# A change to a kernel

A Trainium2 kernel in raw Bass. Each change is traced through the code before it is run; then its result is given, and at the end why.

## The inputs

From the reference program:

~~~python
kernel_name = 'mk_vit_tower_d1_tok_img768_r4_a4e7ed'
~~~

The reference program's inputs, by name, type and shape:

~~~text
x: float32 [16, 3, 64, 64]
L0_tok_W0: float32 [64, 48]
L0_tok_b0: float32 [64]
L0_tok_W1: float32 [64, 192]
L0_tok_b1: float32 [64]
L0_tok_W2: float32 [64, 768]
L0_tok_b2: float32 [64]
L0_tok_Wf: float32 [192, 192]
L0_tok_bf: float32 [192]
L0_tok_idx0: int32 [4096]
L0_tok_idx1: int32 [1024]
L0_tok_idx2: int32 [256]
L0_attn_w_qkv: float32 [192, 576]
L0_attn_w_out: float32 [192, 192]
L0_attn_b_out: float32 [192]
L0_attn_ln_g: float32 [192]
L0_attn_ln_b: float32 [192]
L0_ffn_Wr: float32 [16, 192]
L0_ffn_W1: float32 [16, 192, 768]
L0_ffn_b1: float32 [16, 768]
L0_ffn_W2: float32 [16, 768, 192]
L0_ffn_b2: float32 [16, 192]
~~~

## The kernel

This version passes the check below. Parts that the changes do not touch are left out, as marked.

~~~python
import concourse.bass as bass
from concourse import mybir
from contextlib import ExitStack
def vit_tower(nc, x0, x1, x2, w0t, w1t, w2t, b012, wft, bf, idx0, idx1, idx2, w_qkv, w_out, b_out, ln_g, ln_b,
              wrt, ew1, eb1, ew2, eb2, c_ident, c_tri, c_interp1, c_interp2, c_iota, out):
    fp32, bf16, i32 = mybir.dt.float32, mybir.dt.bfloat16, mybir.dt.int32
    ALU, ACT, AX = mybir.AluOpType, mybir.ActivationFunctionType, mybir.AxisListType
    ds = bass.ds
    P = 128
    B, T, E = out.shape
    TT = T // P
    NT = B * TT
    GP = 16
    C0, C1, C2 = (a.shape[1] // B for a in (x0, x1, x2))
    T1, T2 = idx1.shape[0] // GP, idx2.shape[0] // GP
    EM = w0t.shape[1]
    KH = E // 2
    HD, HEADS = 16, E // 16
    U, HU = 4, HEADS // 4
    HH = HEADS // 2
    NPART = 3
    QPART, KPART = (0, 1, 2, 0, 1, 0), (0, 0, 0, 1, 1, 2)
    KS = len(QPART) * HD
    KM = KS + NPART
    NX1, NX2 = GP * C1 // KH, GP * C2 // KH
    NE, _, FF = ew1.shape
    FC = FF // P
    TOPK = 2
    PAIRS = TOPK * NT
    NTILE = PAIRS + NE - 1
    CG = 8
    EPS = 1e-5
    SCALE = 1.0 / HD ** 0.5
    x2_d = nc.dram_tensor("x2_rows", ((NT + 1) * P, E), fp32).ap()
    g1_d = nc.dram_tensor("level1_patches", (idx1.shape[0], x1.shape[1]), fp32).ap()
    g2_d = nc.dram_tensor("level2_patches", (idx2.shape[0], x2.shape[1]), fp32).ap()
    qk_d = nc.dram_tensor("qk_parts", (2, 2, NPART, E, T), bf16).ap()
    acc_d = nc.dram_tensor("acc_rows", (NT * P + P, E), fp32).ap()
    ctx = ExitStack()
    with ctx:
        def sb(name, shape, dt=fp32):
            return ctx.enter_context(nc.sbuf_tensor(name, shape, dt))
        def ps(name, shape):
            return ctx.enter_context(nc.psum_tensor(name, shape, fp32))
        def sem(name):
            return ctx.enter_context(nc.semaphore(name))
# ... lines 47 to 73 left out
        n_shared, n_pixels = 17800, 5840
        shared = sb("shared", [P, n_shared])
        pixels = sb("pixels", [P, n_pixels])
        def carve(memory, size):
            at = [0]
            def part(shape, dt=fp32):
                n = 1
                for d in shape[1:]:
                    n *= d
                if dt == bf16:
                    n //= 2
                a = memory[0:shape[0], at[0]:at[0] + n]
                at[0] += n
                assert at[0] <= size
                if dt != fp32:
                    a = a.bitcast(dt)
                names = "abcd"[:len(shape) - 1]
                if len(shape) == 2:
                    return a
                return a.rearrange(f"p ({' '.join(names)}) -> p {' '.join(names)}",
                                   **dict(zip(names[1:], shape[2:])))
            return part
# ... lines 96 to 106 left out
        hr = sb("hr", [P, NT, E])
# ... lines 108 to 126 left out
        on = sb("on", [P, TT, HEADS, HD])
# ... lines 128 to 140 left out
        xrow = sb("xrow", [P, NT, E])
# ... lines 142 to 144 left out
        padrow = sb("padrow", [P, E])
        tokid_i = sb("tokid_i", [P, NT], i32)
        padid_i = sb("padid_i", [P, 1], i32)
        late = carve(shared, n_shared)
        onehot = carve(pixels, n_pixels)
        iota = sb("iota", [P, P])
        r_mx = late([P, NT])
        r_ls = late([P, NT, NE])
        r_p = late([P, NT, NE])
        r_sum = late([P, NT])
        r_gates = late([P, TOPK, NT])
        r_gate = [r_gates[:, k, :] for k in range(2)]
# ... lines 157 to 160 left out
        r_cnt = late([P, NT, NE], bf16)
# ... lines 162 to 173 left out
        r_id = late([P, TOPK, NT])
        r_pad = late([P, 1])
        oh_lo = [onehot([P, CG, P]) for p in range(2)]
        oh_hi = [onehot([P, CG, NTILE]) for p in range(2)]
        oh_v = [onehot([P, CG, 2, NTILE]) for p in range(2)]
        r_emp = late([P, NTILE])
# ... lines 180 to 185 left out
        b2b = [late([P, E]) for p in range(2)]
        xt = [late([P, E]) for p in range(2)]
        t_id = late([P, NTILE], i32)
        t_gate = late([P, NTILE])
        gid = [late([P, 1], i32) for p in range(2)]
        aid = [late([P, 1], i32) for p in range(2)]
        xtT = [late([KH + 1, 2, P]) for p in range(2)]
        hT = [late([P, FF]) for p in range(2)]
        ysum = [late([P, E]) for p in range(2)]
        yg8 = [late([P, E]) for p in range(2)]
        BK = ps("BK", [P, 8, 512])
        S, ST, M0, M1 = BK[:, 0:HU, :], BK[:, HU:2 * HU, :], BK[:, 6, :], BK[:, 7, :]
        H = [BK[:, 2 * p:2 * p + 2, :].rearrange("p b n -> p (b n)")[:, 0:FF] for p in range(2)]
        XT = [BK[:, 4 + p, :] for p in range(2)]
        Y = [BK[:, 6 + p, 0:E] for p in range(2)]
        names = ("ld_const ld_idx0 ld_idx1 ld_idx2 ga0 ga1 ga2 ld_w dve_init pool_init ld_pad pool_xs "
# ... lines 202 to 205 left out
                 "ld_xs20 ld_xs21 st_g2 st_g1 ld_g1 st_qk0 st_qk1 ld_qk0 ld_qk1 ld_mx0 ld_mx1 pool_var1 pool_var2 pool_var3 pool_ln pool_h2 pool_r st_acc "
                 "r_dve r_ls r_exp r_cnt pe_rank pe_tot r_id r_tab r_meta oh_hi oh_lo oh_id oh_gate oh_pe st_x2 "
                 "m_x0 m_x1 m_wa0 m_wa1 m_wb0 m_wb1 m_b0 m_b1 m_tr m_xT m_s1 m_gelu m_s2 m_y m_yg m_add m_gid m_gid01 out_done").split()
        s = {n: sem(n) for n in names}
        N_QK = 16 * 2 * NPART
        n_const = 16 * 16
        block = ctx.enter_context(nc.Block())
        def over_images(eng, step):
            step(-2, 0, True, False, False, False, False)
            step(-1, 1, True, True, False, False, False)
            step(0, 0, True, True, True, False, False)
            step(1, 1, True, True, True, True, False)
            step(2, 0, True, True, True, True, True)
            with eng.Fori(1, B // 2 - 2) as k:
                step(2 * k + 1, 1, True, True, True, True, True)
                step(2 * k + 2, 0, True, True, True, True, True)
            step(B - 3, (B - 3) % 2, True, True, True, True, True)
            step(B - 2, (B - 2) % 2, False, True, True, True, True)
            step(B - 1, (B - 1) % 2, False, False, True, True, True)
            step(B, B % 2, False, False, False, True, True)
            step(B + 1, (B + 1) % 2, False, False, False, False, True)
        def apart(eng):
            eng.wait_ge(s["ld_const"], n_const)
        def more(n):
            return not isinstance(n, int) or n + 1 < B
        def half(i, p):
            return (i - p) // 2
        def wait_prev(eng, which, count):
            if not (isinstance(count, int) and count <= 0):
                eng.wait_ge(which, count)
        def moe_loads(sp):
            sp.wait_ge(s["r_tab"], 1)
            def expert(t):
                return sp.value_load(tab[0:1, ds(t, 1)], min_val=0, max_val=NE - 1)
            def fresh(t):
                if isinstance(t, int) and t < 2:
                    return None
                return sp.value_load(r_new[0:1, ds(t, 1)], min_val=0, max_val=1)
            def first(t, p):
                e, new = expert(t), fresh(t)
                wait_prev(sp, s["m_s1"], t - 1)
                sp.dma_start(w1b[p][0:KH, :, :], ew1[ds(e, 1), :, :].rearrange("a (c p) f -> p (a c) f", p=KH),
                             cond=new) \
                    .then_inc(s[f"m_wa{p}"], 16)
                sp.dma_start(w1b[p][KH:KH + 1, 1, :], eb1[ds(e, 1), :], cond=new).then_inc(s[f"m_wa{p}"], 16)
            def second(t, p):
                e, new = expert(t), fresh(t)
                wait_prev(sp, s["m_s2"], t - 1)
                sp.dma_start(w2b[p][:, :, :], ew2[ds(e, 1), :, :].rearrange("a (c p) d -> p (a c) d", p=P),
                             cond=new) \
                    .then_inc(s[f"m_wb{p}"], 16)
                wait_prev(sp, s["m_y"], t - 1)
                sp.dma_start(b2b[p][:, :], eb2[ds(e, 1), :].rearrange("a d -> (a d)").partition_broadcast(P),
                             cond=new) \
                    .then_inc(s[f"m_b{p}"], 16)
            first(0, 0)
            first(1, 1)
            second(0, 0)
            first(2, 0)
            second(1, 1)
            with sp.Fori(1, (NTILE - 3) // 2) as k:
                first(2 * k + 1, 1)
                second(2 * k, 0)
                first(2 * k + 2, 0)
                second(2 * k + 1, 1)
            t = NTILE - 3
            first(t + 1, 1)
            second(t, 0)
            first(t + 2, 0)
            second(t + 1, 1)
            second(t + 2, 0)
            sp.wait_ge(s["m_add"], 16 * NTILE)
            sp.dma_start(out.rearrange("b t e -> (b t) e"), acc_d[0:NT * P, :]).then_inc(s["out_done"], 16)
            sp.wait_ge(s["out_done"], 16)
        def moe_tensor(pe):
            pe.wait_ge(s["r_cnt"], 1)
            f = r_cnt[:, :, :].rearrange("p t e -> p (t e)")
            nc.tensor.matmul(M0, tri16[:, :], f, start=True, stop=True).then_inc(s["pe_rank"], 1)
            nc.tensor.matmul(M1, ones16[:, :], f, start=True, stop=True).then_inc(s["pe_tot"], 1)
            for c in range(PAIRS // CG):
                pe.wait_ge(s["oh_lo"], c + 1)
                pe.wait_ge(s["oh_id"], c + 1)
                pe.wait_ge(s["oh_gate"], c + 1)
                for g in range(CG):
                    last = nc.tensor.matmul(BK[:, 0, 0:2 * NTILE], oh_lo[c % 2][:, g, :],
                                            oh_v[c % 2][:, g, :, :].rearrange("p v t -> p (v t)"),
                                            start=(c == 0 and g == 0), stop=(c == PAIRS // CG - 1 and g == CG - 1))
                last.then_inc(s["oh_pe"], 1)
            pe.wait_ge(s["r_meta"], 1)
            def rows_T(t, k, p):
                pe.wait_ge(s[f"m_x{p}"], 16 * k + 16)
                wait_prev(pe, s["m_xT"], t - 1)
                for c in range(2):
                    last = nc.tensor.matmul(XT[p][0:KH, c * P:(c + 1) * P], xt[p][:, c * KH:(c + 1) * KH],
                                            ident[:, :], start=True, stop=True, is_transpose=True)
                last.then_inc(s["m_tr"], 1)
            def up(t, k, p):
                pe.wait_ge(s["m_xT"], t + 1)
                pe.wait_ge(s[f"m_wa{p}"], 32 * k + 32)
                wait_prev(pe, s["m_gelu"], t - 1)
                for c in range(FC):
                    o = H[p][:, c * P:(c + 1) * P]
                    nc.tensor.matmul(o, w1b[p][0:KH, 0, c * P:(c + 1) * P], xtT[p][0:KH, 0, :], start=True, stop=False)
                    last = nc.tensor.matmul(o, w1b[p][:, 1, c * P:(c + 1) * P], xtT[p][:, 1, :],
                                            start=False, stop=True)
                last.then_inc(s["m_s1"], 1)
            def down(t, k, p):
                pe.wait_ge(s["m_gelu"], t + 1)
                pe.wait_ge(s[f"m_wb{p}"], 16 * k + 16)
                wait_prev(pe, s["m_y"], t - 1)
                for c in range(FC):
                    last = nc.tensor.matmul(Y[p], hT[p][:, c * P:(c + 1) * P], w2b[p][:, c, :],
                                            start=(c == 0), stop=(c == FC - 1))
                last.then_inc(s["m_s2"], 1)
            rows_T(0, 0, 0)
            rows_T(1, 0, 1)
            up(0, 0, 0)
            up(1, 0, 1)
            rows_T(2, 1, 0)
            down(0, 0, 0)
            up(2, 1, 0)
            rows_T(3, 1, 1)
            down(1, 0, 1)
            with pe.Fori(1, (NTILE - 3) // 2) as k:
                up(2 * k + 1, k, 1)
                rows_T(2 * k + 2, k + 1, 0)
                down(2 * k, k, 0)
                up(2 * k + 2, k + 1, 0)
                rows_T(2 * k + 3, k + 1, 1)
                down(2 * k + 1, k, 1)
            t = NTILE - 3
            up(t + 1, t // 2, 1)
            rows_T(t + 2, t // 2 + 1, 0)
            down(t, t // 2, 0)
            up(t + 2, t // 2 + 1, 0)
            down(t + 1, t // 2, 1)
            down(t + 2, t // 2 + 1, 0)
        def moe_scalar(act):
            act.wait_ge(s["r_ls"], 1)
            nc.scalar.activation(r_p[:, :, :], r_ls[:, :, :], ACT.Exp).then_inc(s["r_exp"], 1)
            gate = r_gates[:, :, :].rearrange("p k t -> p (k t)")
            for c in range(PAIRS // CG):
                act.wait_ge(s["oh_hi"], c + 1)
                if c >= 2:
                    act.wait_ge(s["oh_pe"], c - 1)
                for g in range(CG):
                    last = nc.scalar.activation(oh_v[c % 2][:, g, 1, :], oh_hi[c % 2][:, g, :], ACT.Copy,
                                                scale=gate[:, c * CG + g:c * CG + g + 1])
                last.then_inc(s["oh_gate"], 1)
            def gelu(t, k, p):
                act.wait_ge(s["m_s1"], t + 1)
                wait_prev(act, s["m_s2"], t - 1)
                nc.scalar.activation(hT[p][:, :], H[p], ACT.Gelu).then_inc(s["m_gelu"], 1)
            gelu(0, 0, 0)
            gelu(1, 0, 1)
            with act.Fori(1, NTILE // 2) as k:
                gelu(2 * k, k, 0)
                gelu(2 * k + 1, k, 1)
            gelu(NTILE - 1, NTILE // 2, 0)
        def moe_vector(dve):
            done = [0]
            def then(ins):
                done[0] += 1
                ins.then_inc(s["r_dve"], 1)
                dve.wait_ge(s["r_dve"], done[0])
            def over_e(a):
                return a.unsqueeze(2).to_broadcast([P, NT, NE])
            V = nc.vector
# ... lines 374 to 377 left out
            V.tensor_tensor(r_ls[:, :, :], lg[:, :, :], over_e(r_mx[:, :]), ALU.subtract).then_inc(s["r_ls"], 1)
# ... lines 379 to 382 left out
            for k in range(TOPK):
# ... lines 384 to 389 left out
                if k == 0:
                    then(V.scalar_tensor_tensor(r_p[:, :, :], r_hot[0][:, :, :], -2.0, r_p[:, :, :],
                                                ALU.mult, ALU.add))
            V.tensor_tensor(r_cnt[:, :, :], r_hot[0][:, :, :], r_hot[1][:, :, :], ALU.add).then_inc(s["r_cnt"], 1)
            V.tensor_copy(r_pad[:, :], padid_i[:, :])
            V.tensor_copy(r_id[:, 0, :], tokid_i[:, :])
            then(V.tensor_copy(r_id[:, 1, :], tokid_i[:, :]))
            dve.wait_ge(s["pe_tot"], 1)
            tot = M1.rearrange("p (t e) -> p t e", e=NE)
            then(V.tensor_copy(r_ta[0][:, :, :], tot))
# ... lines 400 to 428 left out
            for c in range(PAIRS // CG):
                b, at = c % 2, slice(c * CG, (c + 1) * CG)
                if c == 2:
# ... lines 432 to 435 left out
                    V.tensor_tensor(r_new[:, 2:NTILE], r_tf[:, 2:NTILE], r_tf[:, 0:NTILE - 2], ALU.not_equal)
                    V.tensor_copy(tab[:, :], r_tf[:, :]).then_inc(s["r_tab"], 1)
                if c >= 2:
                    dve.wait_ge(s["oh_id"], c - 1)
                    dve.wait_ge(s["oh_gate"], c - 1)
                V.tensor_tensor(oh_hi[b][:, :, :], iota[:, 0:NTILE].unsqueeze(1).to_broadcast([P, CG, NTILE]),
                                hi[:, at].unsqueeze(2).to_broadcast([P, CG, NTILE]), ALU.is_equal) \
                    .then_inc(s["oh_hi"], 1)
                if c >= 2:
                    dve.wait_ge(s["oh_pe"], c - 1)
                V.tensor_tensor(oh_lo[b][:, :, :], iota[:, :].unsqueeze(1).to_broadcast([P, CG, P]),
                                lo[:, at].unsqueeze(2).to_broadcast([P, CG, P]), ALU.is_equal) \
                    .then_inc(s["oh_lo"], 1)
            dve.wait_ge(s["oh_pe"], PAIRS // CG)
            then(V.tensor_scalar(r_emp[:, :], BK[:, 0, 0:NTILE], 0.0, None, ALU.is_equal))
            then(V.tensor_scalar(r_emp[:, :], r_emp[:, :], r_pad[:, 0:1], None, ALU.mult))
            V.tensor_copy(t_gate[:, :], BK[:, 0, NTILE:2 * NTILE])
            V.scalar_tensor_tensor(t_id[:, :], BK[:, 0, 0:NTILE], -1.0, r_emp[:, :], ALU.add, ALU.add) \
                .then_inc(s["r_meta"], 1)
            def rows_T(t, k, p):
                dve.wait_ge(s["m_tr"], t + 1)
                wait_prev(dve, s["m_s1"], t - 1)
                V.tensor_copy(xtT[p][0:KH, :, :], XT[p][0:KH, 0:2 * P].rearrange("p (c t) -> p c t", c=2)) \
                    .then_inc(s["m_xT"], 1)
            def biased(t, k, p):
                dve.wait_ge(s["m_s2"], t + 1)
                dve.wait_ge(s[f"m_b{p}"], 16 * k + 16)
                wait_prev(dve, s["m_yg"], t - 1)
                V.tensor_tensor(ysum[p][:, :], Y[p], b2b[p][:, :], ALU.add).then_inc(s["m_y"], 1)
            rows_T(0, 0, 0)
            rows_T(1, 0, 1)
            rows_T(2, 1, 0)
            biased(0, 0, 0)
            rows_T(3, 1, 1)
            biased(1, 0, 1)
            with dve.Fori(1, (NTILE - 3) // 2) as k:
                rows_T(2 * k + 2, k + 1, 0)
                biased(2 * k, k, 0)
                rows_T(2 * k + 3, k + 1, 1)
                biased(2 * k + 1, k, 1)
            t = NTILE - 3
            rows_T(t + 2, t // 2 + 1, 0)
            biased(t, t // 2, 0)
            biased(t + 1, t // 2, 1)
            biased(t + 2, t // 2 + 1, 0)
        def moe_gpsimd(pool):
            tok = r_id[:, :, :].rearrange("p k t -> p (k t)")
            for c in range(PAIRS // CG):
                pool.wait_ge(s["oh_hi"], c + 1)
                if c >= 2:
                    pool.wait_ge(s["oh_pe"], c - 1)
                nc.gpsimd.tensor_tensor(oh_v[c % 2][:, :, 0, :], oh_hi[c % 2][:, :, :],
                                        tok[:, c * CG:(c + 1) * CG].unsqueeze(2).to_broadcast([P, CG, NTILE]),
                                        ALU.mult).then_inc(s["oh_id"], 1)
            pool.wait_ge(s["r_meta"], 1)
            pool.wait_ge(s["ld_pad"], 32)
            pool.wait_ge(s["st_x2"], 16)
            pool.wait_ge(s["st_acc"], 16)
            def rows(t, p):
                apart(pool)
                wait_prev(pool, s["m_tr"], t - 1)
                if isinstance(t, int) and t < 2:
                    nc.gpsimd.tensor_copy(gid[p][:, :], t_id[:, ds(t, 1)]).then_inc(s["m_gid01"], 1)
                    pool.wait_ge(s["m_gid01"], t + 1)
                else:
                    nc.gpsimd.tensor_copy(gid[p][:, :], t_id[:, ds(t, 1)]).then_inc(s["m_gid"], 1)
                    apart(pool)
                    pool.wait_ge(s["m_gid"], t - 1)
                nc.gpsimd.indirect_dma_start(xt[p][:, :], None, x2_d,
                                             bass.IndirectOffsetOnAxis(gid[p][:, :], 0)).then_inc(s[f"m_x{p}"], 16)
            def add(t, k, p):
                pool.wait_ge(s["m_y"], t + 1)
                wait_prev(pool, s["m_add"], 16 * t)
                nc.gpsimd.tensor_copy(aid[p][:, :], t_id[:, ds(t, 1)])
                nc.gpsimd.tensor_tensor(yg8[p][:, :], ysum[p][:, :], t_gate[:, ds(t, 1)].to_broadcast([P, E]),
                                        ALU.mult).then_inc(s["m_yg"], 1)
                apart(pool)
                pool.wait_ge(s["m_yg"], t + 1)
                nc.gpsimd.indirect_dma_start(acc_d, bass.IndirectOffsetOnAxis(aid[p][:, :], 0),
                                             yg8[p][:, :], None, compute_op=ALU.add).then_inc(s["m_add"], 16)
            for t in range(3):
                rows(t, t % 2)
            for t in range(2):
                rows(t + 3, (t + 3) % 2)
                add(t, t // 2, t % 2)
            with pool.Fori(1, (NTILE - 3) // 2) as k:
                rows(2 * k + 3, 1)
                add(2 * k, k, 0)
                rows(2 * k + 4, 0)
                add(2 * k + 1, k, 1)
            for t in range(NTILE - 3, NTILE):
                add(t, t // 2, t % 2)
        @block.sync
        def _(sp):
# ... lines 530 to 547 left out
            for dst, src in ((bd[0:GP * C0, 0:EM], w0t), (rr[P - T1:P, :], c_interp1), (rr2[0:T2, :], c_interp2)):
                sp.dma_start(dst, src).then_inc(s["ld_w"], 16)
            sp.wait_ge(s["pool_init"], 3)
            sp.dma_start(x2_d[NT * P:NT * P + P, :], padrow[:, :]).then_inc(s["ld_pad"], 16)
            sp.dma_start(acc_d[NT * P:NT * P + P, :], padrow[:, :]).then_inc(s["ld_pad"], 16)
            def a_mx(i, p, v):
                sp.wait_ge(s["act_nmT"], 2 * i + v + 1)
                sp.dma_start(qs[p][KS:KM, v * HH:(v + 1) * HH, :], nmT[:, v, :]).then_inc(s[f"ld_mx{v}"], 16)
            def st_qk(n, p, which):
                apart(sp)
                sp.wait_ge(s["pool_k3" if which else "pool_q3"], n + 1)
                sp.dma_start(qk_d[p, which].rearrange("b (c r) t -> r b c t", r=KH), qk[:, which, :, :, :]) \
                    .then_inc(s[f"st_qk{p}"], 16)
# ... lines 561 to 569 left out
            def f_xs2(n, p):
                wait_prev(sp, s["pe_xT"], n - 1)
                sp.dma_start(xs2[p][:, :, :], g2_d.rearrange("(t g) (b c) -> b t g c", g=GP, c=C2)[ds(n, 1)]
                             .rearrange("a t g c -> (a t) g c")).then_inc(s[f"ld_xs2{p}"], 16)
# ... lines 574 to 595 left out
            sp.wait_ge(s["st_g1"], 16)
            sp.dma_start(g1[:, :, :], g1_d.rearrange("(t g) n -> t g n", g=GP)).then_inc(s["ld_g1"], 16)
            f_xs2(0, 0)
            over_images(sp, step)
            sp.wait_ge(s["pool_r"], B)
            sp.dma_start(x2_d[0:NT * P, :].rearrange("(t p) e -> p t e", p=P), xrow[:, :, :]).then_inc(s["st_x2"], 16)
            sp.dma_start(acc_d[0:NT * P, :].rearrange("(t p) e -> p t e", p=P), hr[:, :, :]).then_inc(s["st_acc"], 16)
# ... lines 603 to 608 left out
            def transpose(dst, src, n):
                return nc.tensor.matmul(dst, src, ident[0:n, 0:n], start=True, stop=True, is_transpose=True)
# ... lines 611 to 631 left out
            def f_y(n):
                pe.wait_ge(s["act_o12"], n + 1)
                nc.tensor.matmul(M0[:, 0:T], bd[:, :], rr[:, :], start=True, stop=True)
                nc.tensor.matmul(M0[0:EM, T:2 * T], bd2[:, :], rr2[:, :], start=True, stop=True) \
                    .then_inc(s["pe_y"], 1)
# ... lines 637 to 820 left out
            def f_xT(n):
                act.wait_ge(s["pe_xT"], n + 1)
                wait_prev(act, s["pe_y"], n)
                nc.scalar.activation(rr[0:GP * C0, :], M0[0:GP * C0, 0:T], ACT.Copy)
                nc.scalar.activation(x12T[:, :], M0[0:KH, T:2 * T], ACT.Copy).then_inc(s["act_xT"], 1)
            def f_o12(n):
                act.wait_ge(s["pe_o12"], n + 1)
                nc.scalar.activation(bd[P - T1:P, EM:2 * EM], M0[P - T1:P, 0:EM], ACT.Copy)
                nc.scalar.activation(bd2[0:T2, :], M0[0:T2, EM:2 * EM], ACT.Copy) \
                    .then_inc(s["act_o12"], 1)
            def f_y(n):
                act.wait_ge(s["pe_y"], n + 1)
                wait_prev(act, s["pe_h"], n)
                nc.scalar.activation(y01[:, :], M0[:, 0:T], ACT.Identity, bias=bias01[:, :])
                nc.scalar.activation(y2[0:EM, :], M0[0:EM, T:2 * T], ACT.Identity, bias=bias2[:, :]) \
                    .then_inc(s["act_y"], 1)
            def f_x1T(n):
                act.wait_ge(s["pe_x1T"], n + 1)
                wait_prev(act, s["pe_v"], n)
                nc.scalar.activation(x1T[:, :, :].rearrange("p c t -> p (c t)"), M0[0:KH, :], ACT.Copy) \
                    .then_inc(s["act_x1T"], 1)
            def f_qk(n, p, which, scale, ready, done):
                act.wait_ge(ready, n + 1)
                if which == 0:
                    wait_prev(act, s[f"st_qk{1 - p}"], 32 * half(n + 1, 1 - p))
                nc.scalar.activation(qk[:, which, 0, :, :].rearrange("p h t -> p (h t)"), M0[0:KH, :], ACT.Copy,
                                     scale=scale).then_inc(done, 1)
            def f_qk2(n, which, ready, done):
                act.wait_ge(ready, n + 1)
                nc.scalar.activation(qk[:, which, 1, :, :].rearrange("p h t -> p (h t)"), qkr[which][:, :], ACT.Copy) \
                    .then_inc(done, 1)
# ... lines 852 to 857 left out
            def a_nmT(i, v):
                act.wait_ge(s["pe_nmT"], 2 * i + v + 1)
                nc.scalar.activation(nmT[:, v, :], M1[0:NPART * HH, 0:T], ACT.Copy).then_inc(s["act_nmT"], 1)
            def a_exp(i, u):
                act.wait_ge(s["pe_st"], U * i + u + 1)
                wait_prev(act, s["pe_pv"], U * i + u - 1)
                nc.scalar.activation(pT[u % 2][:, :, :], ST[:, :, :], ACT.Exp).then_inc(s["act_exp"], 1)
            def a_oT(i, u):
                act.wait_ge(s["pe_pv"], U * i + u + 1)
                if u == 0:
                    wait_prev(act, s["pe_oT"], TT * i)
                nc.scalar.activation(oT[:, u, :], M1[0:HU * 32, 0:T], ACT.Copy).then_inc(s["act_oT"], 1)
            def b_onT(j):
                act.wait_ge(s["pe_onT"], j + 1)
                wait_prev(act, s["pe_yat"], j)
                nc.scalar.activation(onT[:, :], M1[0:KH, :], ACT.Copy).then_inc(s["act_onT"], 1)
            def b_x2T(j):
                act.wait_ge(s["pe_x2T"], j + 1)
                wait_prev(act, s["pe_lg"], j)
                nc.scalar.activation(x2T[:, :], M1[0:KH, :], ACT.Copy).then_inc(s["act_x2T"], 1)
# ... lines 878 to 942 left out
            def normalize(dst, src, mv, rs):
                for t in range(TT):
                    last = nc.vector.tensor_scalar(dst(t), src(t), mv[:, t, 0:1], rs[:, t:t + 1],
                                                   ALU.subtract, ALU.mult)
                return last
            def f_h(n):
                dve.wait_ge(s["pe_h"], n + 1)
                dst = hr[:, ds(TT * n, TT), :]
                nc.vector.tensor_copy(dst, M0[:, 0:TT * E].rearrange("p (t e) -> p t e", e=E)) \
                    .then_inc(s["dve_h"], 1)
# ... lines 953 to 958 left out
            def f_x1(n):
                dve.wait_ge(s["pool_rs1"], n + 1)
                wait_prev(dve, s["pe_x1T"], n)
                normalize(lambda t: xn1[:, t, :], lambda t: hr[:, ds(TT * n + t, 1), :].rearrange("p a e -> p (a e)"),
                          mv1, rs1).then_inc(s["dve_x1"], 1)
            def f_qk(n, which, scale, ready, done):
                dve.wait_ge(ready, n + 1)
                nc.vector.scalar_tensor_tensor(qkr[which][:, :], M0[0:KH, :], scale,
                                               qk[:, which, 0, :, :].rearrange("p h t -> p (h t)"),
                                               ALU.mult, ALU.subtract).then_inc(done, 1)
# ... lines 969 to 985 left out
            def b_yb(j):
                dve.wait_ge(s["pe_yat"], j + 1)
                nc.vector.tensor_tensor(yb[:, :, :], M1[:, 0:TT * E].rearrange("p (t e) -> p t e", e=E),
                                        bout_b[:, :].unsqueeze(1).to_broadcast([P, TT, E]), ALU.add) \
                    .then_inc(s["dve_yb"], 1)
            def b_yst(j):
                apart(dve)
                dve.wait_ge(s["dve_yb"], j + 1)
                norm_stats(lambda t: yb[:, t, :], st2, mv2, s["dve_st2"], s["dve_mv2"], j)
            def b_yn(j):
                dve.wait_ge(s["pool_rs2"], j + 1)
                wait_prev(dve, s["pool_h2"], j)
                normalize(lambda t: yn[:, t, :], lambda t: yb[:, t, :], mv2, rs2).then_inc(s["dve_yn"], 1)
# ... lines 999 to 1010 left out
            def b_lg(j):
                dve.wait_ge(s["pe_lg"], j + 1)
                nc.vector.tensor_copy(lg[:, ds(TT * j, TT), :], M1[:, 0:TT * NE].rearrange("p (t e) -> p t e", e=NE)) \
                    .then_inc(s["dve_lg"], 1)
# ... lines 1015 to 1053 left out
        def _(pool):
            nc.gpsimd.memset(mhalf[:, :], -0.5)
            nc.gpsimd.memset(epsc[:, :], EPS)
            nc.gpsimd.memset(padrow[:, :], 0.0).then_inc(s["pool_init"], 1)
            pool.wait_ge(s["pool_init"], 1)
            nc.gpsimd.iota(padid_i[:, :], [[0, 1]], base=NT * P + 1, channel_multiplier=1) \
                .then_inc(s["pool_init"], 1)
            nc.gpsimd.iota(tokid_i[:, :], [[P, NT]], base=1, channel_multiplier=1).then_inc(s["pool_init"], 1)
            pool.wait_ge(s["ld_idx2"], 16)
            for c in range(T2 * GP // P):
                nc.gpsimd.indirect_dma_start(g2[:, c, :], None, x2,
                                             bass.IndirectOffsetOnAxis(i2[:, c:c + 1], 0)).then_inc(s["ga2"], 16)
            pool.wait_ge(s["ld_idx1"], 16)
            for c in range(T1 * GP // P):
# ... lines 1068 to 1090 left out
            def f_qk3(n, which, ready, done):
                pool.wait_ge(ready, n + 1)
                nc.gpsimd.tensor_tensor(qk[:, which, 2, :, :].rearrange("p h t -> p (h t)"), qkr[which][:, :],
                                        qk[:, which, 1, :, :].rearrange("p h t -> p (h t)"),
                                        ALU.subtract).then_inc(done, 1)
# ... lines 1096 to 1128 left out
                    nc.gpsimd.tensor_tensor(hj, hj, yl[:, :, :], ALU.add).then_inc(s["pool_h2"], 1)
# ... lines 1130 to 1135 left out
                    nc.gpsimd.tensor_tensor(hj2, hj2, x2c[:, :, :], ALU.add).then_inc(s["pool_r"], 1)
# ... lines 1137 to 1156 left out
def kernel(**inputs):
# ... lines 1158 to 1163 left out
    B, C, H, _ = x.shape
    T, P = 256, 128
    def patches(p):
        h = H // p
        t = x.reshape(B, C, h, p, h, p).transpose(2, 4, 0, 3, 5, 1)
        return t.reshape(h * h, B * p * p * C)
# ... lines 1170 to 1172 left out
    arrays = {
# ... lines 1174 to 1184 left out
        "c_iota": np.tile(np.arange(P, dtype=np.float32), (P, 1)),
# ... lines 1186 to 1188 left out
    args = [nc.dram_tensor(n, v.shape, mybir.dt.from_np(v.dtype), kind="ExternalInput").ap()
            for n, v in arrays.items()]
    args.append(nc.dram_tensor("out", (B, T, 192), mybir.dt.float32, kind="ExternalOutput").ap())
# ... lines 1192 to 1195 left out
~~~

## The check

Each version is built for the chip and then run in the instruction-level simulator with its race detector on. The run must end, and the outputs must be finite and agree with the reference within bounds. A version can fail by a data race, a semaphore race, a deadlock, NaN or inf, wrong values, a read of memory that it has not written, or a refusal by the build. The simulator fills memory that was never written with NaN and refuses most reads of bytes that still belong to an earlier tile. The race detector takes semaphore waits and drains, with what follows from them, as order. Queue order serves between TensorE's matmuls and transposes, except in the row-tile case below; on another engine it does not order a compute instruction's write after an earlier compute instruction's read, whatever the distance. It also counts as data races, when nothing orders them, two engines on one PSUM bank and 32-partition quadrant, reads included; two matmuls from different row tiles of one tiling mode into one bank and quadrant; and two Pool instructions in which different Q7 cores both read or both write the same 16 partitions, the cores being counted from each operand's start partition. A wait on an engine's compute instruction covers its earlier compute instructions. Most reads of SBUF or PSUM bytes last written under another tensor's name are refused, padding included.

## Change 1, to the kernel above

~~~diff
--- before.py
+++ after.py
@@ -35,7 +35,8 @@
     g1_d = nc.dram_tensor("level1_patches", (idx1.shape[0], x1.shape[1]), fp32).ap()
     g2_d = nc.dram_tensor("level2_patches", (idx2.shape[0], x2.shape[1]), fp32).ap()
     qk_d = nc.dram_tensor("qk_parts", (2, 2, NPART, E, T), bf16).ap()
-    acc_d = nc.dram_tensor("acc_rows", (NT * P + P, E), fp32).ap()
+    NTOK, FIRST = NT * P, NT * P + P
+    pair_d = nc.dram_tensor("pair_rows", (FIRST + NTOK + NTILE * P, E), fp32).ap()
     ctx = ExitStack()
     with ctx:
         def sb(name, shape, dt=fp32):
@@ -144,7 +145,7 @@
         x2c = sb("x2c", [P, TT, E])
         padrow = sb("padrow", [P, E])
         tokid_i = sb("tokid_i", [P, NT], i32)
-        padid_i = sb("padid_i", [P, 1], i32)
+        padid_i = sb("padid_i", [P, NTILE], i32)
         late = carve(shared, n_shared)
         onehot = carve(pixels, n_pixels)
         iota = sb("iota", [P, P])
@@ -152,7 +153,7 @@
         r_ls = late([P, NT, NE])
         r_p = late([P, NT, NE])
         r_sum = late([P, NT])
-        r_gates = late([P, TOPK, NT])
+        r_gates = sb("r_gates", [P, TOPK, NT])
         r_gate = [r_gates[:, k, :] for k in range(2)]
         r_eq = late([P, NT, NE])
         r_key = late([P, NT, NE])
@@ -172,10 +173,10 @@
         r_hi = late([P, TOPK, NT])
         r_lo = late([P, TOPK, NT])
         r_id = late([P, TOPK, NT])
-        r_pad = late([P, 1])
+        r_pad = late([P, NTILE])
         oh_lo = [onehot([P, CG, P]) for p in range(2)]
         oh_hi = [onehot([P, CG, NTILE]) for p in range(2)]
-        oh_v = [onehot([P, CG, 2, NTILE]) for p in range(2)]
+        oh_v = [onehot([P, CG, NTILE]) for p in range(2)]
         r_emp = late([P, NTILE])
         r_tt = late([P, NTILE, NE])
         r_tf = late([P, NTILE])
@@ -184,15 +185,17 @@
         w1b = [late([KH + 1, 2, FF]) for p in range(2)]
         w2b = [late([P, FC, E]) for p in range(2)]
         b2b = [late([P, E]) for p in range(2)]
-        xt = [late([P, E]) for p in range(2)]
-        t_id = late([P, NTILE], i32)
-        t_gate = late([P, NTILE])
-        gid = [late([P, 1], i32) for p in range(2)]
-        aid = [late([P, 1], i32) for p in range(2)]
+        NB = 4
+        xt = [late([P, E]) for b in range(NB)]
+        r_df = late([P, NTILE])
+        r_of = late([P, NTILE])
+        t_src = late([P, NTILE], i32)
+        t_dst = late([P, NTILE], i32)
         xtT = [late([KH + 1, 2, P]) for p in range(2)]
         hT = [late([P, FF]) for p in range(2)]
-        ysum = [late([P, E]) for p in range(2)]
-        yg8 = [late([P, E]) for p in range(2)]
+        ysum = [late([P, E]) for b in range(NB)]
+        CT, NC = 4, NT // 4
+        pair1 = carve(shared, n_shared)([P, NT, E])
         BK = ps("BK", [P, 8, 512])
         S, ST, M0, M1 = BK[:, 0:HU, :], BK[:, HU:2 * HU, :], BK[:, 6, :], BK[:, 7, :]
         H = [BK[:, 2 * p:2 * p + 2, :].rearrange("p b n -> p (b n)")[:, 0:FF] for p in range(2)]
@@ -203,9 +206,11 @@
                  "pe_oT pe_onT pe_yat pe_x2T pe_lg act_xT act_o12 act_y act_x1T act_q act_k act_nmT act_exp "
                  "act_oT act_onT act_x2T dve_max pool_nmp pool_nm dve_on dve_rden dve_h dve_st1 dve_mv1 dve_x1 dve_q dve_k pool_q3 pool_k3 act_q2 act_k2 act_v "
                  "dve_yb dve_st2 dve_mv2 dve_yn dve_st3 dve_mv3 dve_x2 dve_lg pool_rs1 pool_rs2 pool_rs3 "
-                 "ld_xs20 ld_xs21 st_g2 st_g1 ld_g1 st_qk0 st_qk1 ld_qk0 ld_qk1 ld_mx0 ld_mx1 pool_var1 pool_var2 pool_var3 pool_ln pool_h2 pool_r st_acc "
-                 "r_dve r_ls r_exp r_cnt pe_rank pe_tot r_id r_tab r_meta oh_hi oh_lo oh_id oh_gate oh_pe st_x2 "
-                 "m_x0 m_x1 m_wa0 m_wa1 m_wb0 m_wb1 m_b0 m_b1 m_tr m_xT m_s1 m_gelu m_s2 m_y m_yg m_add m_gid m_gid01 out_done").split()
+                 "ld_xs20 ld_xs21 st_g2 st_g1 ld_g1 st_qk0 st_qk1 ld_qk0 ld_qk1 ld_mx0 ld_mx1 pool_var1 pool_var2 pool_var3 pool_ln pool_h2 pool_r "
+                 "r_dve r_ls r_exp r_cnt pe_rank pe_tot r_id r_tab r_meta oh_hi oh_lo oh_id oh_pe st_x2 "
+                 "m_x0 m_x1 m_x2 m_x3 m_wa0 m_wa1 m_wb0 m_wb1 m_b0 m_b1 m_tr m_xT m_s1 m_gelu m_s2 m_y "
+                 "m_sc0 m_sc1 m_sc2 m_sc3 ld_p0 ld_p1 ld_p2 ld_p3 ld_p4 ld_p5 ld_p6 ld_p7 c_first c_out "
+                 "out_done").split()
         s = {n: sem(n) for n in names}
         N_QK = 16 * 2 * NPART
         n_const = 16 * 16
@@ -233,6 +238,8 @@
         def wait_prev(eng, which, count):
             if not (isinstance(count, int) and count <= 0):
                 eng.wait_ge(which, count)
+        def tile_at(k, n):
+            return k + n // 4, n % 4
         def moe_loads(sp):
             sp.wait_ge(s["r_tab"], 1)
             def expert(t):
@@ -259,24 +266,26 @@
                              cond=new) \
                     .then_inc(s[f"m_b{p}"], 16)
             first(0, 0)
-            first(1, 1)
-            second(0, 0)
-            first(2, 0)
-            second(1, 1)
-            with sp.Fori(1, (NTILE - 3) // 2) as k:
-                first(2 * k + 1, 1)
-                second(2 * k, 0)
-                first(2 * k + 2, 0)
-                second(2 * k + 1, 1)
-            t = NTILE - 3
-            first(t + 1, 1)
-            second(t, 0)
-            first(t + 2, 0)
-            second(t + 1, 1)
-            second(t + 2, 0)
-            sp.wait_ge(s["m_add"], 16 * NTILE)
-            sp.dma_start(out.rearrange("b t e -> (b t) e"), acc_d[0:NT * P, :]).then_inc(s["out_done"], 16)
-            sp.wait_ge(s["out_done"], 16)
+            for t in range(2):
+                first(t + 1, (t + 1) % 2)
+                second(t, t % 2)
+            with sp.Fori(0, (NTILE - 3) // 4) as k:
+                for j in range(4):
+                    first(4 * k + j + 3, (j + 1) % 2)
+                    second(4 * k + j + 2, j % 2)
+            second(NTILE - 1, (NTILE - 1) % 2)
+            for b in range(NB):
+                sp.wait_ge(s[f"m_sc{b}"], 16 * ((NTILE - b + NB - 1) // NB))
+            for c in range(NC):
+                at = slice(c * CT, (c + 1) * CT)
+                for dst, row in ((xrow, 0), (pair1, FIRST)):
+                    sp.dma_start(dst[:, at, :], pair_d[row:row + NTOK, :].rearrange("(p t) e -> p t e", t=NT)[:, at, :]) \
+                        .then_inc(s[f"ld_p{c}"], 16)
+            for c in range(NC):
+                sp.wait_ge(s["c_out"], c + 1)
+                sp.dma_start(out.rearrange("b (t p) e -> p (b t) e", p=P)[:, c * CT:(c + 1) * CT, :],
+                             hr[:, c * CT:(c + 1) * CT, :]).then_inc(s["out_done"], 16)
+            sp.wait_ge(s["out_done"], 16 * NC)
         def moe_tensor(pe):
             pe.wait_ge(s["r_cnt"], 1)
             f = r_cnt[:, :, :].rearrange("p t e -> p (t e)")
@@ -285,23 +294,23 @@
             for c in range(PAIRS // CG):
                 pe.wait_ge(s["oh_lo"], c + 1)
                 pe.wait_ge(s["oh_id"], c + 1)
-                pe.wait_ge(s["oh_gate"], c + 1)
                 for g in range(CG):
-                    last = nc.tensor.matmul(BK[:, 0, 0:2 * NTILE], oh_lo[c % 2][:, g, :],
-                                            oh_v[c % 2][:, g, :, :].rearrange("p v t -> p (v t)"),
+                    last = nc.tensor.matmul(BK[:, 0, 0:NTILE], oh_lo[c % 2][:, g, :], oh_v[c % 2][:, g, :],
                                             start=(c == 0 and g == 0), stop=(c == PAIRS // CG - 1 and g == CG - 1))
                 last.then_inc(s["oh_pe"], 1)
             pe.wait_ge(s["r_meta"], 1)
-            def rows_T(t, k, p):
-                pe.wait_ge(s[f"m_x{p}"], 16 * k + 16)
+            def rows_T(q, r):
+                t, p = 4 * q + r, r % 2
+                pe.wait_ge(s[f"m_x{r}"], 16 * q + 16)
                 wait_prev(pe, s["m_xT"], t - 1)
                 for c in range(2):
-                    last = nc.tensor.matmul(XT[p][0:KH, c * P:(c + 1) * P], xt[p][:, c * KH:(c + 1) * KH],
+                    last = nc.tensor.matmul(XT[p][0:KH, c * P:(c + 1) * P], xt[r][:, c * KH:(c + 1) * KH],
                                             ident[:, :], start=True, stop=True, is_transpose=True)
                 last.then_inc(s["m_tr"], 1)
-            def up(t, k, p):
+            def up(q, r):
+                t, p = 4 * q + r, r % 2
                 pe.wait_ge(s["m_xT"], t + 1)
-                pe.wait_ge(s[f"m_wa{p}"], 32 * k + 32)
+                pe.wait_ge(s[f"m_wa{p}"], 64 * q + 32 * (r // 2) + 32)
                 wait_prev(pe, s["m_gelu"], t - 1)
                 for c in range(FC):
                     o = H[p][:, c * P:(c + 1) * P]
@@ -309,59 +318,42 @@
                     last = nc.tensor.matmul(o, w1b[p][:, 1, c * P:(c + 1) * P], xtT[p][:, 1, :],
                                             start=False, stop=True)
                 last.then_inc(s["m_s1"], 1)
-            def down(t, k, p):
+            def down(q, r):
+                t, p = 4 * q + r, r % 2
                 pe.wait_ge(s["m_gelu"], t + 1)
-                pe.wait_ge(s[f"m_wb{p}"], 16 * k + 16)
+                pe.wait_ge(s[f"m_wb{p}"], 32 * q + 16 * (r // 2) + 16)
                 wait_prev(pe, s["m_y"], t - 1)
                 for c in range(FC):
                     last = nc.tensor.matmul(Y[p], hT[p][:, c * P:(c + 1) * P], w2b[p][:, c, :],
                                             start=(c == 0), stop=(c == FC - 1))
                 last.then_inc(s["m_s2"], 1)
-            rows_T(0, 0, 0)
-            rows_T(1, 0, 1)
-            up(0, 0, 0)
-            up(1, 0, 1)
-            rows_T(2, 1, 0)
-            down(0, 0, 0)
-            up(2, 1, 0)
-            rows_T(3, 1, 1)
-            down(1, 0, 1)
-            with pe.Fori(1, (NTILE - 3) // 2) as k:
-                up(2 * k + 1, k, 1)
-                rows_T(2 * k + 2, k + 1, 0)
-                down(2 * k, k, 0)
-                up(2 * k + 2, k + 1, 0)
-                rows_T(2 * k + 3, k + 1, 1)
-                down(2 * k + 1, k, 1)
-            t = NTILE - 3
-            up(t + 1, t // 2, 1)
-            rows_T(t + 2, t // 2 + 1, 0)
-            down(t, t // 2, 0)
-            up(t + 2, t // 2 + 1, 0)
-            down(t + 1, t // 2, 1)
-            down(t + 2, t // 2 + 1, 0)
+            rows_T(0, 0)
+            rows_T(0, 1)
+            up(0, 0)
+            up(0, 1)
+            rows_T(0, 2)
+            down(0, 0)
+            with pe.Fori(0, (NTILE - 3) // 4) as k:
+                for j in range(4):
+                    up(*tile_at(k, j + 2))
+                    rows_T(*tile_at(k, j + 3))
+                    down(*tile_at(k, j + 1))
+            up(*tile_at(0, NTILE - 1))
+            down(*tile_at(0, NTILE - 2))
+            down(*tile_at(0, NTILE - 1))
         def moe_scalar(act):
             act.wait_ge(s["r_ls"], 1)
             nc.scalar.activation(r_p[:, :, :], r_ls[:, :, :], ACT.Exp).then_inc(s["r_exp"], 1)
-            gate = r_gates[:, :, :].rearrange("p k t -> p (k t)")
-            for c in range(PAIRS // CG):
-                act.wait_ge(s["oh_hi"], c + 1)
-                if c >= 2:
-                    act.wait_ge(s["oh_pe"], c - 1)
-                for g in range(CG):
-                    last = nc.scalar.activation(oh_v[c % 2][:, g, 1, :], oh_hi[c % 2][:, g, :], ACT.Copy,
-                                                scale=gate[:, c * CG + g:c * CG + g + 1])
-                last.then_inc(s["oh_gate"], 1)
-            def gelu(t, k, p):
+            def gelu(q, r):
+                t, p = 4 * q + r, r % 2
                 act.wait_ge(s["m_s1"], t + 1)
                 wait_prev(act, s["m_s2"], t - 1)
                 nc.scalar.activation(hT[p][:, :], H[p], ACT.Gelu).then_inc(s["m_gelu"], 1)
-            gelu(0, 0, 0)
-            gelu(1, 0, 1)
-            with act.Fori(1, NTILE // 2) as k:
-                gelu(2 * k, k, 0)
-                gelu(2 * k + 1, k, 1)
-            gelu(NTILE - 1, NTILE // 2, 0)
+            for t in range(3):
+                gelu(0, t)
+            with act.Fori(0, (NTILE - 3) // 4) as k:
+                for j in range(4):
+                    gelu(*tile_at(k, j + 3))
         def moe_vector(dve):
             done = [0]
             def then(ins):
@@ -393,7 +385,7 @@
             V.tensor_tensor(r_cnt[:, :, :], r_hot[0][:, :, :], r_hot[1][:, :, :], ALU.add).then_inc(s["r_cnt"], 1)
             V.tensor_copy(r_pad[:, :], padid_i[:, :])
             V.tensor_copy(r_id[:, 0, :], tokid_i[:, :])
-            then(V.tensor_copy(r_id[:, 1, :], tokid_i[:, :]))
+            then(V.tensor_scalar(r_id[:, 1, :], tokid_i[:, :], float(FIRST), None, ALU.add))
             dve.wait_ge(s["pe_tot"], 1)
             tot = M1.rearrange("p (t e) -> p t e", e=NE)
             then(V.tensor_copy(r_ta[0][:, :, :], tot))
@@ -437,7 +429,6 @@
                     V.tensor_copy(tab[:, :], r_tf[:, :]).then_inc(s["r_tab"], 1)
                 if c >= 2:
                     dve.wait_ge(s["oh_id"], c - 1)
-                    dve.wait_ge(s["oh_gate"], c - 1)
                 V.tensor_tensor(oh_hi[b][:, :, :], iota[:, 0:NTILE].unsqueeze(1).to_broadcast([P, CG, NTILE]),
                                 hi[:, at].unsqueeze(2).to_broadcast([P, CG, NTILE]), ALU.is_equal) \
                     .then_inc(s["oh_hi"], 1)
@@ -448,83 +439,72 @@
                     .then_inc(s["oh_lo"], 1)
             dve.wait_ge(s["oh_pe"], PAIRS // CG)
             then(V.tensor_scalar(r_emp[:, :], BK[:, 0, 0:NTILE], 0.0, None, ALU.is_equal))
-            then(V.tensor_scalar(r_emp[:, :], r_emp[:, :], r_pad[:, 0:1], None, ALU.mult))
-            V.tensor_copy(t_gate[:, :], BK[:, 0, NTILE:2 * NTILE])
-            V.scalar_tensor_tensor(t_id[:, :], BK[:, 0, 0:NTILE], -1.0, r_emp[:, :], ALU.add, ALU.add) \
-                .then_inc(s["r_meta"], 1)
-            def rows_T(t, k, p):
+            then(V.tensor_tensor(r_emp[:, :], r_emp[:, :], r_pad[:, :], ALU.mult))
+            then(V.scalar_tensor_tensor(r_df[:, :], BK[:, 0, 0:NTILE], -1.0, r_emp[:, :], ALU.add, ALU.add))
+            then(V.tensor_scalar(r_of[:, :], r_df[:, :], float(FIRST), float(FIRST), ALU.is_ge, ALU.mult))
+            then(V.tensor_tensor(r_of[:, :], r_df[:, :], r_of[:, :], ALU.subtract))
+            V.tensor_scalar(t_src[:, :], r_of[:, :], float(NTOK), None, ALU.min).then_inc(s["r_meta"], 1)
+            V.tensor_copy(t_dst[:, :], r_df[:, :]).then_inc(s["r_meta"], 1)
+            def rows_T(q, r):
+                t, p = 4 * q + r, r % 2
                 dve.wait_ge(s["m_tr"], t + 1)
                 wait_prev(dve, s["m_s1"], t - 1)
                 V.tensor_copy(xtT[p][0:KH, :, :], XT[p][0:KH, 0:2 * P].rearrange("p (c t) -> p c t", c=2)) \
                     .then_inc(s["m_xT"], 1)
-            def biased(t, k, p):
+            def biased(q, r):
+                t, p = 4 * q + r, r % 2
                 dve.wait_ge(s["m_s2"], t + 1)
-                dve.wait_ge(s[f"m_b{p}"], 16 * k + 16)
-                wait_prev(dve, s["m_yg"], t - 1)
-                V.tensor_tensor(ysum[p][:, :], Y[p], b2b[p][:, :], ALU.add).then_inc(s["m_y"], 1)
-            rows_T(0, 0, 0)
-            rows_T(1, 0, 1)
-            rows_T(2, 1, 0)
-            biased(0, 0, 0)
-            rows_T(3, 1, 1)
-            biased(1, 0, 1)
-            with dve.Fori(1, (NTILE - 3) // 2) as k:
-                rows_T(2 * k + 2, k + 1, 0)
-                biased(2 * k, k, 0)
-                rows_T(2 * k + 3, k + 1, 1)
-                biased(2 * k + 1, k, 1)
-            t = NTILE - 3
-            rows_T(t + 2, t // 2 + 1, 0)
-            biased(t, t // 2, 0)
-            biased(t + 1, t // 2, 1)
-            biased(t + 2, t // 2 + 1, 0)
+                dve.wait_ge(s[f"m_b{p}"], 32 * q + 16 * (r // 2) + 16)
+                wait_prev(dve, s[f"m_sc{r}"], 16 * q)
+                V.tensor_tensor(ysum[r][:, :], Y[p], b2b[p][:, :], ALU.add).then_inc(s["m_y"], 1)
+            for t in range(3):
+                rows_T(0, t)
+            for t in range(4):
+                biased(0, t)
+                rows_T(*tile_at(0, t + 3))
+            with dve.Fori(1, (NTILE - 3) // 4) as k:
+                for j in range(4):
+                    biased(k, j)
+                    rows_T(*tile_at(k, j + 3))
+            for t in range(NTILE - 3, NTILE):
+                biased(*tile_at(0, t))
+            for c in range(NC):
+                dve.wait_ge(s[f"ld_p{c}"], 32)
+                for k, rows in ((0, xrow), (1, pair1)):
+                    for t in range(c * CT, (c + 1) * CT):
+                        last = V.scalar_tensor_tensor(hr[:, t, :], rows[:, t, :], r_gate[k][:, t:t + 1], hr[:, t, :],
+                                                      ALU.mult, ALU.add)
+                    last.then_inc(s["c_out" if k else "c_first"], 1)
+                    if k == 0:
+                        dve.wait_ge(s["c_first"], c + 1)
         def moe_gpsimd(pool):
             tok = r_id[:, :, :].rearrange("p k t -> p (k t)")
             for c in range(PAIRS // CG):
                 pool.wait_ge(s["oh_hi"], c + 1)
                 if c >= 2:
                     pool.wait_ge(s["oh_pe"], c - 1)
-                nc.gpsimd.tensor_tensor(oh_v[c % 2][:, :, 0, :], oh_hi[c % 2][:, :, :],
+                nc.gpsimd.tensor_tensor(oh_v[c % 2][:, :, :], oh_hi[c % 2][:, :, :],
                                         tok[:, c * CG:(c + 1) * CG].unsqueeze(2).to_broadcast([P, CG, NTILE]),
                                         ALU.mult).then_inc(s["oh_id"], 1)
-            pool.wait_ge(s["r_meta"], 1)
-            pool.wait_ge(s["ld_pad"], 32)
+            pool.wait_ge(s["r_meta"], 2)
+            pool.wait_ge(s["ld_pad"], 16)
             pool.wait_ge(s["st_x2"], 16)
-            pool.wait_ge(s["st_acc"], 16)
-            def rows(t, p):
-                apart(pool)
-                wait_prev(pool, s["m_tr"], t - 1)
-                if isinstance(t, int) and t < 2:
-                    nc.gpsimd.tensor_copy(gid[p][:, :], t_id[:, ds(t, 1)]).then_inc(s["m_gid01"], 1)
-                    pool.wait_ge(s["m_gid01"], t + 1)
-                else:
-                    nc.gpsimd.tensor_copy(gid[p][:, :], t_id[:, ds(t, 1)]).then_inc(s["m_gid"], 1)
-                    apart(pool)
-                    pool.wait_ge(s["m_gid"], t - 1)
-                nc.gpsimd.indirect_dma_start(xt[p][:, :], None, x2_d,
-                                             bass.IndirectOffsetOnAxis(gid[p][:, :], 0)).then_inc(s[f"m_x{p}"], 16)
-            def add(t, k, p):
+            def rows(t):
+                if t >= NB:
+                    pool.wait_ge(s["m_tr"], t - NB + 1)
+                nc.gpsimd.indirect_dma_start(xt[t % NB][:, :], None, x2_d,
+                                             bass.IndirectOffsetOnAxis(t_src[:, t:t + 1], 0)) \
+                    .then_inc(s[f"m_x{t % NB}"], 16)
+            def place(t):
                 pool.wait_ge(s["m_y"], t + 1)
-                wait_prev(pool, s["m_add"], 16 * t)
-                nc.gpsimd.tensor_copy(aid[p][:, :], t_id[:, ds(t, 1)])
-                nc.gpsimd.tensor_tensor(yg8[p][:, :], ysum[p][:, :], t_gate[:, ds(t, 1)].to_broadcast([P, E]),
-                                        ALU.mult).then_inc(s["m_yg"], 1)
-                apart(pool)
-                pool.wait_ge(s["m_yg"], t + 1)
-                nc.gpsimd.indirect_dma_start(acc_d, bass.IndirectOffsetOnAxis(aid[p][:, :], 0),
-                                             yg8[p][:, :], None, compute_op=ALU.add).then_inc(s["m_add"], 16)
-            for t in range(3):
-                rows(t, t % 2)
-            for t in range(2):
-                rows(t + 3, (t + 3) % 2)
-                add(t, t // 2, t % 2)
-            with pool.Fori(1, (NTILE - 3) // 2) as k:
-                rows(2 * k + 3, 1)
-                add(2 * k, k, 0)
-                rows(2 * k + 4, 0)
-                add(2 * k + 1, k, 1)
-            for t in range(NTILE - 3, NTILE):
-                add(t, t // 2, t % 2)
+                nc.gpsimd.indirect_dma_start(pair_d, bass.IndirectOffsetOnAxis(t_dst[:, t:t + 1], 0),
+                                             ysum[t % NB][:, :], None).then_inc(s[f"m_sc{t % NB}"], 16)
+            for t in range(NB):
+                rows(t)
+            for t in range(NTILE):
+                if t + NB < NTILE:
+                    rows(t + NB)
+                place(t)
         @block.sync
         def _(sp):
             sp.dma_start(i0[:, :, :], idx0.rearrange("(c p g) -> p c g", c=TT, g=GP)).then_inc(s["ld_idx0"], 16)
@@ -549,7 +529,6 @@
                 sp.dma_start(dst, src).then_inc(s["ld_w"], 16)
             sp.wait_ge(s["pool_init"], 3)
             sp.dma_start(x2_d[NT * P:NT * P + P, :], padrow[:, :]).then_inc(s["ld_pad"], 16)
-            sp.dma_start(acc_d[NT * P:NT * P + P, :], padrow[:, :]).then_inc(s["ld_pad"], 16)
             def a_mx(i, p, v):
                 sp.wait_ge(s["act_nmT"], 2 * i + v + 1)
                 sp.dma_start(qs[p][KS:KM, v * HH:(v + 1) * HH, :], nmT[:, v, :]).then_inc(s[f"ld_mx{v}"], 16)
@@ -598,8 +577,7 @@
             f_xs2(0, 0)
             over_images(sp, step)
             sp.wait_ge(s["pool_r"], B)
-            sp.dma_start(x2_d[0:NT * P, :].rearrange("(t p) e -> p t e", p=P), xrow[:, :, :]).then_inc(s["st_x2"], 16)
-            sp.dma_start(acc_d[0:NT * P, :].rearrange("(t p) e -> p t e", p=P), hr[:, :, :]).then_inc(s["st_acc"], 16)
+            sp.dma_start(x2_d[0:NT * P, :].rearrange("(p t) e -> p t e", t=NT), xrow[:, :, :]).then_inc(s["st_x2"], 16)
             moe_loads(sp)
         @block.tensor
         def _(pe):
@@ -1056,9 +1034,9 @@
             nc.gpsimd.memset(epsc[:, :], EPS)
             nc.gpsimd.memset(padrow[:, :], 0.0).then_inc(s["pool_init"], 1)
             pool.wait_ge(s["pool_init"], 1)
-            nc.gpsimd.iota(padid_i[:, :], [[0, 1]], base=NT * P + 1, channel_multiplier=1) \
+            nc.gpsimd.iota(padid_i[:, :], [[P, NTILE]], base=FIRST + NTOK + 1, channel_multiplier=1) \
                 .then_inc(s["pool_init"], 1)
-            nc.gpsimd.iota(tokid_i[:, :], [[P, NT]], base=1, channel_multiplier=1).then_inc(s["pool_init"], 1)
+            nc.gpsimd.iota(tokid_i[:, :], [[1, NT]], base=1, channel_multiplier=NT).then_inc(s["pool_init"], 1)
             pool.wait_ge(s["ld_idx2"], 16)
             for c in range(T2 * GP // P):
                 nc.gpsimd.indirect_dma_start(g2[:, c, :], None, x2,
~~~

### Trace

1. Hunks in order.
- `acc_d` becomes `pair_d`, with `NTOK`, `FIRST` and one block of pad rows per tile.
- `padid_i` and `r_pad` grow to NTILE columns. `r_gates` leaves `shared` for its own tensor.
- `oh_v` loses the gate plane.
- `xt` and `ysum` get four slots. `t_id`, `t_gate`, `gid`, `aid` and `yg8` go; `r_df`, `r_of`, `t_src` and `t_dst` come.
- `pair1` is another carve from word 0 of `shared`.
- Semaphores: `m_x2..3`, `m_sc0..3`, `ld_p0..7`, `c_first`, `c_out` in; `st_acc`, `oh_gate`, `m_yg`, `m_add`, `m_gid*` out.
- Loops of all engines go four tiles per trip, and Pool is unrolled.
- The final sum moves to VectorE, eight chunks, into `hr`.
- Token rows become `(p t)`; both iotas change.

2. Sizes. `M1.rearrange("p (t e)", e=NE)` is copied into [P,NT,NE], so NT*NE=512. The eight `ld_p` names match NC=NT//4 for NT=32, giving NE=16, NTILE=64+15=79. Check: 2·8·128 + 2·8·79 + 2·8·2·79 = 5840 = `n_pixels`. So NTOK=4096, FIRST=4224, and `pair_d` has 4224+4096+10112=18432 rows.

3. Space. `late` changes by −64 (`r_gates`) +78 (`r_pad`) +384 (`xt`) −162 (ids, gate) +316 (four new tables) +384 −384 = +552 words. The other carved parts are partly left out, so the total against 17800 cannot be formed. The separate tensors grow by only 572 bytes per partition. `pair1` takes 32·192=6144 words, inside its size. `onehot` shrinks.

4. Do the ids decode? `tokid_i` = 1+32p+t, and `st_x2` stores [p,t] at row 32p+t: they agree. The second choice adds 4224, at most 8320. An empty slot t,p gets 8321+128t+p, then −1: 8320..18431, the last row. `r_of` subtracts 4224 where `r_df` ≥ 4224: choice 1 gives the token; empty gives ≥4096, cut by `ALU.min` to 4096, the zeroed pad row. Choice 0 is at most 4095 and stays. All fit exactly in fp32. Each link passes through `then`, so VectorE read-after-write is closed.

5. `r_meta` now counts two. PE waits for 1; is bank 0 still being read? The last reader of `BK[:, 0, 0:NTILE]` is the `r_df` instruction, waited by `then` before `t_src`. Pool waits for 2, covering `t_dst`. Closed.

6. One-hot phase. ScalarE no longer reads `oh_hi`; VectorE's reuse waits `oh_id` c−1, Pool's reuse of `oh_v` waits `oh_pe` c−1, and PE waits `oh_lo` and `oh_id`. The matmul has N=79, with `oh_v` and the output [P,79].

7. SP loads. firsts 0,1,2 and seconds 0,1; then k=0: first 3..6, second 2..5; k=18: first 75..78, second 74..77; then second(78). Parity (4k+j+3)%2=(j+1)%2. All of 0..78 occur once, in the old relative order, with the same `m_s1`, `m_s2` and `m_y` guards. There are 14 calls as before, so the value loads do not multiply.

8. PE. k=0: up 2, rows 3, down 1, and on to up 5, rows 6, down 4; k=18 ends up 77, rows 78, down 76; then up 78, down 77, 78. Counts: `m_wa` 64q+32(r//2)+32 = 32(t//2)+32, and `m_wb` likewise halves. Down(1) waits `m_y` ≥ 4k = 0 in the first trip, trivially true. ScalarE: gelu 0..2, then 4k+j+3 up to 78.

9. VectorE. rows 0..2; (b0,r3),(b1,r4),(b2,r5),(b3,r6); k=1: b4,r7; k=18: b75,r78; then b76..78. Does anything block? up 3 needs `m_xT` 4, placed after b0, which needs down 0, which PE issues before up 2. b4 needs `m_sc0` ≥ 16, from place(0), after rows(4), which needs only `m_tr` ≥ 1. No cycle.

10. Slots. rows(t) waits `m_tr` ≥ t−3, so tile t−4 has left `xt[t%4]`; that transpose had waited the full `m_x{r}`. One gather per semaphore is in flight. `ysum[r]` is rewritten only after `m_sc{r}` ≥ 16q, so the scatter has read it and `m_sc{r}` never has two in flight. The DMA semaphore warning in the Trainium skill page "DMA: Bandwidth & Descriptors" about sharing one semaphore is met.

11. Two scatters into `pair_d` can overlap in time, since place(t) does not wait for place(t−1). Do they share bytes? Real pairs have unique rows (token, or 4224+token), and pad rows are unique by tile and partition. It is a plain write, and disjoint rows are no conflict. A detector taking the whole tensor would object; the check speaks of the same memory, and the rows differ.

12. Final waits: (79−b+3)//4 = 20,20,20,19, matching tiles 0..76, 1..77, 2..78, 3..75. After these SP loads `xrow` and `pair1`. Old reader of `xrow`: the `st_x2` DMA, waited by Pool before its first gather. Old users of `shared[0:6144]` include the router tables (ordered by `r_meta`). `tab` and `r_new`, also in `shared`, are read by SP itself, before weight DMAs whose completions feed `m_sc`. All closed. `r_gates` is needed afterward and now lies outside. `shared` is one tensor name, so the alias is not a foreign read.

13. Are all rows read back written? Rows 0..4095 and 4224..8319 hold every pair once; the gap 4096..4223 is not loaded. Row 32p+t returns to [p,t], where `r_gate[k][:, t:t+1]` holds that token's gate.

14. Sum. `hr` was finished by Pool; SP waited `pool_r` ≥ B before, and VectorE reaches it through `ld_p{c}` ≥ 32, the total of its two DMAs. The second pass waits `c_first` ≥ c+1, then `c_out` orders the store. `out` "b (t p) e -> p (b t) e": b stride is TT times the t stride, so the merge is regular. Operands are fp32 SBUF with a pointer scalar, legal on VectorE. `out_done` reaches 16·8.

15. `ld_pad` has one DMA and a wait of 16. The semaphore count grows by ten; visible names stay below the 256 on the core, of which some are reserved.

16. Forecast: no fault was followed to failure. The riskiest new access is the `pair1` load over live carvings, closed by `sp.wait_ge(s[f"m_sc{b}"], ...)`. Remaining doubts are the unformed `late` total and how overlapping scatters are judged. A pass is expected.

Verdict before the run: it passes the check (chance of passing: 77 in 100).

### Result

The version passed the check. It also gave the right result on a Trainium2 chip.

## Why change 1 passed

A near version failed with a data race:

~~~text
RaceCondition: Single-core race (core 0)
WRITE(pair_rows) without proper synchronization with prior op WRITE(pair_rows) that updates m_sc1 to 144, but this WRITE only waited on m_sc1 >= 128. Both are SDMA packets (numbered per (queue, engine) ring, over the whole run, in the order their producers registered them): prior is packet #113 on SWDGE queue 0 (qPoolDynamic) engine 10; current is packet #115 on SWDGE queue 0 (qPoolDynamic) engine 10: same ring (engine 10), but no packet from #113 up to (not including) #115 carries DMB or WB, and a bit on the later packet itself orders nothing before it. Remedy: DMB or WB on the earlier packet [cut]
[cut]
~~~

From that version to this one:

~~~diff
--- before.py
+++ after.py
@@ -37,5 +37,5 @@
     qk_d = nc.dram_tensor("qk_parts", (2, 2, NPART, E, T), bf16).ap()
     NTOK, FIRST = NT * P, NT * P + P
-    pair_d = nc.dram_tensor("pair_rows", (FIRST + NTOK, E), fp32).ap()
+    pair_d = nc.dram_tensor("pair_rows", (FIRST + NTOK + NTILE * P, E), fp32).ap()
     ctx = ExitStack()
     with ctx:
@@ -146,5 +146,5 @@
         padrow = sb("padrow", [P, E])
         tokid_i = sb("tokid_i", [P, NT], i32)
-        padid_i = sb("padid_i", [P, 1], i32)
+        padid_i = sb("padid_i", [P, NTILE], i32)
         late = carve(shared, n_shared)
         onehot = carve(pixels, n_pixels)
@@ -174,5 +174,5 @@
         r_lo = late([P, TOPK, NT])
         r_id = late([P, TOPK, NT])
-        r_pad = late([P, 1])
+        r_pad = late([P, NTILE])
         oh_lo = [onehot([P, CG, P]) for p in range(2)]
         oh_hi = [onehot([P, CG, NTILE]) for p in range(2)]
@@ -440,8 +440,9 @@
             dve.wait_ge(s["oh_pe"], PAIRS // CG)
             then(V.tensor_scalar(r_emp[:, :], BK[:, 0, 0:NTILE], 0.0, None, ALU.is_equal))
-            then(V.tensor_scalar(r_emp[:, :], r_emp[:, :], r_pad[:, 0:1], None, ALU.mult))
+            then(V.tensor_tensor(r_emp[:, :], r_emp[:, :], r_pad[:, :], ALU.mult))
             then(V.scalar_tensor_tensor(r_df[:, :], BK[:, 0, 0:NTILE], -1.0, r_emp[:, :], ALU.add, ALU.add))
             then(V.tensor_scalar(r_of[:, :], r_df[:, :], float(FIRST), float(FIRST), ALU.is_ge, ALU.mult))
-            V.tensor_tensor(t_src[:, :], r_df[:, :], r_of[:, :], ALU.subtract).then_inc(s["r_meta"], 1)
+            then(V.tensor_tensor(r_of[:, :], r_df[:, :], r_of[:, :], ALU.subtract))
+            V.tensor_scalar(t_src[:, :], r_of[:, :], float(NTOK), None, ALU.min).then_inc(s["r_meta"], 1)
             V.tensor_copy(t_dst[:, :], r_df[:, :]).then_inc(s["r_meta"], 1)
             def rows_T(q, r):
@@ -1034,5 +1035,5 @@
             nc.gpsimd.memset(padrow[:, :], 0.0).then_inc(s["pool_init"], 1)
             pool.wait_ge(s["pool_init"], 1)
-            nc.gpsimd.iota(padid_i[:, :], [[0, 1]], base=NT * P + 1, channel_multiplier=1) \
+            nc.gpsimd.iota(padid_i[:, :], [[P, NTILE]], base=FIRST + NTOK + 1, channel_multiplier=1) \
                 .then_inc(s["pool_init"], 1)
             nc.gpsimd.iota(tokid_i[:, :], [[1, NT]], base=1, channel_multiplier=NT).then_inc(s["pool_init"], 1)
~~~

The change drops the accumulating scatter that waited on `m_add` each tile. `place(t)` waits only for `m_y`, so plain scatters of neighbouring tiles may be in flight together; `m_sc{r}` holds back only the tile four later that reuses the slot. The Trainium skill's page "DMA: Bandwidth & Descriptors" states that DMAs on one engine or queue are not ordered. Safety therefore rests on disjoint destination rows.

Real pairs have token or `FIRST` + token. Empty slots are kept apart by `[[P, NTILE]], base=FIRST + NTOK + 1`, giving row 8320 + 128t + p, inside 18432 rows. `ALU.min` with `NTOK` sends every empty gather to the zeroed row 4096, where reads may coincide.

In the near version `[[0, 1]], base=NT * P + 1` gave every tile pad row 4096 + p. The message shows two unordered writes of `pair_rows`: the prior brings `m_sc1` to 144, the ninth scatter on that slot, tile 33; the later waited only for 128. It names no rows; likely both tiles had an empty slot on the same partition. The deciding rule, overlap without a completion wait, comes from the message and that page. Those pad rows are never loaded back, so by the code the near race could not alter `out`; on a chip that is not run. The first kernel was protected by `wait_prev(pool, s["m_add"], 16 * t)`.

The trace in hindsight. The forecast was right. Step 11 decided it, with the row range from step 4: overlapping scatters, unique rows for pairs and for pads. Step 3 is false where it says "the separate tensors grow by only 572 bytes per partition"; `padid_i` adds 78 words and `r_gates` 64, which is 142 words or 568 bytes. Nothing hung on it. The result settles both doubts left open: the `late` total, which rests on left-out carvings, fits, and the race detector accepts overlapping scatters to disjoint rows of one tensor.

To carry over. When accumulating scatters that wait on each other become plain scatters kept in flight together, check that every destination row is unique across tiles, padding rows included, since queue order does not order DMA writes.
